# A change to a kernel

A Trainium2 kernel in raw Bass. Each change is traced through the code before it is run; then its result is given, and at the end why.

## The inputs

The reference program's inputs, by name, type and shape:

~~~text
x: float32 [3125, 256]
src: int32 [50000]
dst: int32 [50000]
edge_attr_64: float32 [50000, 64]
L0_gnn_W1: float32 [64, 256]
L0_gnn_b1: float32 [256]
L0_gnn_W2: float32 [256, 256]
L0_gnn_b2: float32 [256]
L0_gnn_U1: float32 [512, 256]
L0_gnn_c1: float32 [256]
L0_gnn_U2: float32 [256, 256]
L0_gnn_c2: float32 [256]
L0_mix_wq: float32 [256, 256]
L0_mix_wk: float32 [256, 256]
L0_mix_wv: float32 [256, 256]
L0_mix_wo: float32 [256, 256]
L0_mix_bo: float32 [256]
L0_mix_ln_k_g: float32 [64]
L0_mix_ln_k_b: float32 [64]
L0_mix_ln_v_g: float32 [64]
L0_mix_ln_v_b: float32 [64]
L0_ffn_gate_w: float32 [256, 16]
L0_ffn_gate_b: float32 [16]
L0_ffn_w1: float32 [16, 256, 512]
L0_ffn_w2: float32 [16, 256, 512]
L0_ffn_w3: float32 [16, 512, 256]
~~~

## The kernel

This version passes the check below. Parts that the changes do not touch are left out, as marked.

~~~python
import concourse.bass as bass
import concourse.mybir as mybir
from contextlib import ExitStack
f32 = mybir.dt.float32
f32r = mybir.dt.float32r
bf16 = mybir.dt.bfloat16
i32 = mybir.dt.int32
ALU = mybir.AluOpType
ACT = mybir.ActivationFunctionType
X = mybir.AxisListType.X
P = 128
N, D, E, RB = 3125, 256, 50000, 64
DC = D // P
# ... lines 14 to 25 left out
HEADS, HD = 4, 64
# ... lines 27 to 72 left out
def gps_layer(nc, x_d, src_d, dst_d, first_d, rbf_d, W1_d, b1_d, W2_d, b2_d, U1_d, c1_d, U2_d, c2_d,
# ... lines 74 to 78 left out
    with ctx:
# ... lines 80 to 85 left out
        before = sb("before", [P, P])
# ... lines 87 to 100 left out
        wkv = sb("wkv", [P, DC, 2 * D])
# ... lines 102 to 116 left out
        v_p = sb("v_p", [P, DC * 8])
        M = wkv[:, :, 0:D]
# ... lines 119 to 199 left out
        tB = [marks(mem, at, (b - a) * 2 * NS).rearrange("p (n v w) -> p n v w", v=2, w=NS)
              for (mem, at), a, b in zip(((flat3(U1), 0), (flat3(h1f), 0), (flat3(wkv), 0), (big, EV + 4608)),
# ... lines 202 to 226 left out
        s_wkv = sem("wkv_in")
        s_cen = sem("wkv_centred")
# ... lines 229 to 235 left out
        s_dve = sem("vector_steps")
        s_wsum = sem("wkv_heads_summed")
# ... lines 238 to 330 left out
        def _(sp):
            def row(ap, n, parts=P):
                return ap.rearrange("(a n) -> a n", a=1).to_broadcast([parts, n])
# ... lines 334 to 338 left out
            sp.dma_start(basei[:, :], first_d.to_broadcast([P, NG])).then_inc(s_edge, 16)
            sp.dma_start(srcs[:, :], src_d).then_inc(s_src, 16)
            params = [
# ... lines 342 to 345 left out
                (kgb[:, 0, 0:HD], row(kg_d, HD)), (kgb[:, 0, HD:P], row(kg_d, HD)),
                (kgb[:, 1, 0:HD], row(kb_d, HD)), (kgb[:, 1, HD:P], row(kb_d, HD)),
                (vgb[0:HD, 0:1], vg_d.rearrange("(n a) -> n a", a=1)),
                (vgb[HD:P, 0:1], vg_d.rearrange("(n a) -> n a", a=1)),
                (vgb[0:HD, 1:2], vb_d.rearrange("(n a) -> n a", a=1)),
                (vgb[HD:P, 1:2], vb_d.rearrange("(n a) -> n a", a=1)),
# ... lines 352 to 372 left out
            def store_xn2(t):
                sp.wait_ge(s_xn2, t + 1)
                sp.dma_start(xn2_d[t * P:(t + 1) * P, 0:D], xn[t % XN2B]).then_inc(s_xn2st[t % XN2B], 16)
            for v in range(NB):
                for t in range(*XN2AT.get(v, (0, 0))):
                    store_xn2(t)
                for t0, end in CHUNKS:
                    if (end - 1) // 2 == v:
                        sp.wait_ge(s_x1, v + 3)
                        full = min(end, NT - 1)
                        sp.dma_start(out_d[t0 * P:full * P, :].rearrange("(t p) d -> p t d", p=P), x[:, t0:full, :])\
                            .then_inc(s_acc, 16)
                        if end == NT:
                            sp.dma_start(out_d[full * P:N, :], x[0:LAST, full, :]).then_inc(s_acc, 16)
            for t in range(*CHUNKS[-1]):
                store_xn2(t)
            sp.wait_ge(s_wt, 1)
            sp.dma_start(xn2_d[:, D:XW].rearrange("(t p) k -> p t k", p=P), wts).then_inc(s_wst, 16)
            sp.wait_ge(s_texp, 1)
            def load_w(i, p, first=False):
                e = sp.value_load(texp[0:1, ds(i, 1)], min_val=0, max_val=NX - 1)
                for r in range(3):
                    if not first:
                        sp.wait_ge(s_wlo[r], i - 1)
                    if r < 2:
                        for m, w_d in enumerate((w1_d, w2_d)):
                            sp.dma_start(wst[r][p][:, 2 * m:2 * m + 2, :],
                                         w_d[ds(e, 1), :, r * SB:(r + 1) * SB].rearrange("e (c p) h -> p (e c) h", p=P))\
                                .then_inc(s_win[r][p], 16)
                    else:
                        sp.dma_start(wst[r][p], w3_d[ds(e, 1), :, :].rearrange("e (c p) h -> p (e c) h", p=P))\
                            .then_inc(s_win[r][p], 16)
            load_w(0, 0, True)
            load_w(1, 1, True)
            sp.wait_ge(s_texp, 2)
            end = last_pair(sp, lastp)
            with sp.Fori(1, CAPB // 2) as j:
                with sp.If(end > j - 1):
                    load_w(j * 2, 0)
                    load_w(j * 2 + 1, 1)
            for p in range(2):
                sp.wait_ge(s_yst[p], 32 * end + 32)
            sp.sem_inc(s_out, 1)
            sp.wait_ge(s_out, 1)
        @block.gpsimd
        def _(pool):
            made = [0]
            def link(ins):
                made[0] += 1
                ins.then_inc(s_pc, 1)
                pool.wait_ge(s_pc, made[0])
            pool.memset(x[:, NT - 1, :], 0.0).then_inc(s_xpad, 1)
            link(pool.memset(ident[:, :], 0.0))
            link(pool.affine_select(out=ident[:, :], in_=ident[:, :], compare_op=ALU.not_equal, fill=1.0,
                                    base=0, pattern=[[-1, P]], channel_multiplier=1))
            link(pool.memset(ones[:, :], 1.0))
            link(pool.affine_select(out=before[:, :], in_=ones[:, :], compare_op=ALU.is_gt, fill=0.0,
                                    base=0, pattern=[[1, P]], channel_multiplier=-1))
            link(pool.iota(iota[:, :], [[1, FW]], base=0, channel_multiplier=0,
                           allow_small_or_imprecise_dtypes=True))
            link(pool.iota(tile_of[:, :, :], [[1, NT], [0, 2]], base=0, channel_multiplier=0,
                           allow_small_or_imprecise_dtypes=True))
            link(pool.iota(row_of[:, :], [[1, 2]], base=1, channel_multiplier=2,
                           allow_small_or_imprecise_dtypes=True))
            link(pool.affine_select(out=valid[:, :], in_=ones[:, 0:1], compare_op=ALU.is_gt, fill=0.0,
                                    base=LAST, pattern=[[0, 1]], channel_multiplier=-1))
            for p in range(2):
                link(pool.memset(khs[p][:, :, P:P + 2], 1.0))
            link(pool.iota(spare[:, :], [[0, CAPB], [P, SB // P]], base=NP, channel_multiplier=1,
                           allow_small_or_imprecise_dtypes=True))
            pool.sem_inc(s_const, 1)
            def low(halves, of):
                return pool.tensor_tensor(halves[1], of, halves[0].bitcast(f32), ALU.subtract)
            def add_biases(t):
                pool.wait_ge(s_xn, t + 1)
                pool.tensor_tensor(x[:, t, :], x[:, t, :], cb[:, 0, :], ALU.add).then_inc(s_xcb, 1)
            def scale_v(t):
                pool.wait_ge(s_kvr, t + 1)
                pool.wait_ge(s_khp, t + 1)
                pool.tensor_tensor(vhs[t % 2].rearrange("p (h d) -> p h d", d=HD),
# ... lines 453 to 464 stand in the diff
                pool.tensor_copy(dstf[:, :], dsti)
                link(pool.tensor_copy(basef[:, :], basei[:, :]))
                link(pool.tensor_scalar(basef[:, :], basef[:, :], 0.0, float(AW - W), ALU.max, ALU.min))
                pool.tensor_copy(basei[:, :], basef[:, :])
                link(pool.tensor_tensor(g(rel[:, :]), g(dstf[:, :]),
                                        basef[:, :].unsqueeze(2).to_broadcast([P, NG, ET]), ALU.subtract))
                pool.tensor_scalar(cover, rel[:, :], 0.0, None, ALU.is_ge)
                link(pool.tensor_scalar(below, rel[:, :], float(W), None, ALU.is_lt))
                link(pool.tensor_tensor(cover, cover, below, ALU.mult))
            def edges_left():
                link(pool.tensor_scalar(dstf[:, :], dstf[:, :], 1.0, None, ALU.add))
                link(pool.tensor_tensor(cover, dstf[:, :], cover, ALU.mult))
                link(pool.tensor_tensor(dstf[:, :], dstf[:, :], cover, ALU.subtract))
                link(pool.tensor_scalar(dstf[:, :], dstf[:, :], -1.0, None, ALU.add))
# ... lines 479 to 485 stand in the diff
            edges_left()
            for t in range(NT):
                scale_v(t)
                add_biases(t)
            for p in range(XB):
                pool.wait_ge(s_xnst[p], 16 * ((NT + XB - 1 - p) // XB))
            pool.wait_ge(s_src, 16)
            def edges(n0):
                for i in range(NG):
                    pool.wait_ge(s_msg, n0 + max(i + 1, HB))
                    if type(n0) is not int:
                        pool.sem_inc(s_turn, 1)
                    for s in range(ET):
                        col = i * ET + s
                        pool.indirect_dma_start(hg[i % HB][:, s, :], None, xn_d[:, :],
                                                bass.IndirectOffsetOnAxis(srcs[:, col:col + 1], 0))\
                            .then_inc(s_hg[i % HB], 16)
            pool.wait_ge(s_kh, NT)
            pool.wait_ge(s_flag, 1)
            left = pool.value_load(flag[0:1, 0:1], min_val=0, max_val=E)
            edges(0)
            with pool.If(left > 0):
                with pool.Fori(0, NW) as w:
                    edges((w + 1) * NG)
            def node_low(v, q, n=2):
                for k, (halves, src) in enumerate(((xns[q], xnT), (ags[q], agg))):
                    pool.wait_ge(s_nhi, v * 2 + k + 1)
                    last = low([h[:, :, 0:n * P] for h in halves], src[:, :, ds(v * 2 * P, n * P)])
                last.then_inc(s_nlo, 1)
            def silu_low(v, q, n=2):
                pool.wait_ge(s_shi, v + 1)
                low([h[:, :, 0:n * P] for h in sts[q]], sst[q][:, :, 0:n * P]).then_inc(s_slo, 1)
            pool.sem_inc(s_slo, 2)
            for k in range(2):
                for q in range(2):
                    pool.wait_ge(s_nhi, 2 * k + q + 1)
                    low((xns, ags)[k][q], (xnT, agg)[k][:, :, q * 2 * P:(q + 1) * 2 * P])\
                        .then_inc((s_nxl, s_nlo)[k], 1)
            silu_low(0, 0)
            node_low(2, 0)
            with pool.Fori(0, NB // 2 - 2) as j:
                silu_low(j * 2 + 1, 1)
                node_low(j * 2 + 3, 1)
                silu_low(j * 2 + 2, 0)
                node_low(j * 2 + 4, 0)
            silu_low(NB - 4, 1)
            node_low(NB - 2, 1)
            silu_low(NB - 3, 0)
            node_low(NB - 1, 0, 1)
            silu_low(NB - 2, 1)
            silu_low(NB - 1, 0, 1)
            for p in range(XN2B):
                pool.wait_ge(s_xn2st[p], 16 * ((NT + XN2B - 1 - p) // XN2B))
            pool.wait_ge(s_wst, 16)
            pool.wait_ge(s_tabi, 1)
            def gather_slots(i, p):
                pool.wait_ge(s_xsp, i + 1)
                pool.wait_ge(s_wsl, i + 1)
                if type(i) is int and i < 4:
                    at = tab[:, 2 * i:2 * i + 2]
                    pool.sem_inc(s_sidx, 1)
                else:
                    at = idx[p][:, 0:2]
                    pool.tensor_copy(at, tab[:, ds(i * 2, 2)]).then_inc(s_sidx, 1)
                    pool.wait_ge(s_tabi, 1)
                    pool.wait_ge(s_sidx, i + 1)
                for s in range(2):
                    pool.indirect_dma_start(xs[p][:, s, :], None, xn2_d[:, :],
                                            bass.IndirectOffsetOnAxis(at[:, s:s + 1], 0)).then_inc(s_xs[p], 16)
            def scatter_slots(i, jp, p):
                pool.wait_ge(s_tabi, 2)
                pool.tensor_copy(idx[p][:, 2:4], dest[:, ds(i * 2, 2)]).then_inc(s_didx, 1)
                pool.wait_ge(s_tabi, 2)
                pool.wait_ge(s_y, i + 3)
                if not (type(i) is int and i == 0):
                    pool.wait_ge(s_yst[1 - p], (jp + p) * 32)
                pool.wait_ge(s_didx, i + 3)
                pool.sem_inc(s_turn, 1)
                for s in range(2):
                    pool.indirect_dma_start(out_d[:, :], bass.IndirectOffsetOnAxis(idx[p][:, 2 + s:3 + s], 0),
                                            ys[p][:, s, :], None, bounds_check=N - 1, oob_is_err=False,
                                            compute_op=ALU.add).then_inc(s_yst[p], 16)
            pool.sem_inc(s_didx, 2)
            for i in range(4):
                gather_slots(i, i % 2)
            pool.wait_ge(s_texp, 2)
            end = last_pair(pool, lastp)
            pool.wait_ge(s_acc, 16 * (len(CHUNKS) + 1))
            gather_slots(4, 0)
            scatter_slots(0, 0, 0)
            gather_slots(5, 1)
            scatter_slots(1, 0, 1)
            with pool.Fori(3, CAPB // 2) as j:
                with pool.If(end > j - 1):
                    gather_slots(j * 2, 0)
                    scatter_slots(j * 2 - 4, j - 2, 0)
                    gather_slots(j * 2 + 1, 1)
                    scatter_slots(j * 2 - 3, j - 2, 1)
            for k in range(2):
                scatter_slots(end * 2 - 2 + 2 * k, end - 1 + k, 0)
                scatter_slots(end * 2 - 1 + 2 * k, end - 1 + k, 1)
        @block.scalar
        def _(act):
            def row(ap, n, parts=P):
                return ap.rearrange("(a n) -> a n", a=1).to_broadcast([parts, n])
            act.dma_start(wkv[:, :, :], wkvT_d.rearrange("(c p) n -> p c n", p=P)).then_inc(s_wkv, 16)
            act.dma_start(cb[:, 0, :], row(c2_d, D)).then_inc(s_cb, 16)
            act.dma_start(cb[:, 1, :], row(bo_d, D)).then_inc(s_cb, 16)
            act.sem_inc(s_kvd, 2)
            def copy_xt(t):
                act.wait_ge(s_tp, t + 3)
                act.copy(xnT[:, :, t * P:(t + 1) * P], ps[:, t % 2, 0:D].rearrange("p (c q) -> p c q", c=DC))\
                    .then_inc(s_xt, 1)
            def drain_kv(t):
                act.wait_ge(s_kv, t + 3)
                act.copy(kvc[:, t, :], ps[:, 2 + t % 2, :])
                act.wait_ge(s_sq, t + 1)
                act.activation(sq[t % 2], ps[:, 2 + t % 2, :], ACT.Square, scale=1.0 / 8).then_inc(s_kvd, 1)
            def clear(u):
                a, b = u * 2 * D, min((u + 1) * 2 * D, EV)
                if a >= EV:
                    return
                act.wait_ge(s_kh, u + 1)
                act.wait_ge(s_vh, u + 1)
# ... lines 610 to 615 stand in the diff
                if t + 2 < NT:
                    copy_xt(t + 2)
                drain_kv(t)
                if t > KLAG:
                    clear(t - KLAG - 1)
            act.wait_ge(s_par, 16 * NPAR)
            for dst, src in ((W1s[0], W1[:, :]), (W2s[0], W2[:, :, :])):
                act.copy(dst, src).then_inc(s_whi, 1)
            act.sem_inc(s_silu, 4)
            act.wait_ge(s_sq, NT + 2)
            def edges(n0, h0):
                def rbf_high(i, j, p):
                    act.wait_ge(s_rbf[p], (h0 + j + 1) * 16)
                    act.wait_ge(s_w1, (n0 + i) * 2 + 2)
                    act.copy(rbs[p], rbf[p][:, :]).then_inc(s_rhi, 1)
                def silu(i, p):
                    act.wait_ge(s_hlo, n0 + i + 1)
                    for m in range(DC):
                        act.wait_ge(s_w1, (n0 + i) * 2 + 5 + m)
                        act.activation(h1f[:, m, :], ps[:, m, :], ACT.Silu, bias=b1[:, m:m + 1]).then_inc(s_silu, 1)
                    act.wait_ge(s_w2, (n0 + i) * 2 + 2)
                    act.wait_ge(s_silu, (n0 + i) * 2 + 6)
                    act.copy(h1s[p][0], h1f[:, :, :]).then_inc(s_hhi, 1)
                def tanh(i, p):
                    act.wait_ge(s_zb, (n0 + i) * 2 + 6)
                    act.activation(th[p], th[p], ACT.Tanh, scale=0.5).then_inc(s_th, 1)
                rbf_high(0, 0, 0)
                rbf_high(1, 0, 1)
                silu(0, 0)
                rbf_high(2, 1, 0)
                silu(1, 1)
                rbf_high(3, 1, 1)
                def pair(j):
                    silu(j * 2 + 2, 0)
                    tanh(j * 2, 0)
                    rbf_high(j * 2 + 4, j + 2, 0)
                    silu(j * 2 + 3, 1)
                    tanh(j * 2 + 1, 1)
                    rbf_high(j * 2 + 5, j + 2, 1)
                def pair_cast(j):
                    pair(j)
                    if type(n0) is int and 6 <= j < 9:
                        act.wait_ge(s_mv, 3)
                        dst, src = ((U1s[0], U1[:, :, :]), (UMs[0][:, 0:DC, :], U2[:, :, :]),
                                    (UMs[0][:, DC:2 * DC, :], M))[j - 6]
                        act.copy(dst, src).then_inc(s_uhi, 1)
                steps(act, n0, 0, NG // 2 - 2, pair_cast)
                silu(NG - 2, 0)
                tanh(NG - 4, 0)
                silu(NG - 1, 1)
                tanh(NG - 3, 1)
                tanh(NG - 2, 0)
                tanh(NG - 1, 1)
            act.wait_ge(s_flag, 1)
            left = act.value_load(flag[0:1, 0:1], min_val=0, max_val=E)
            edges(0, 0)
            with act.If(left > 0):
                with act.Fori(0, NW) as w:
                    edges((w + 1) * NG, (w + 1) * (NG // 2))
            act.sem_inc(s_us, 2)
            def node_high(v, q, n=2, parts=(0, 1)):
                act.wait_ge(s_ux, v + 1)
                for k in parts:
                    act.copy((xns, ags)[k][q][0][:, :, 0:n * P], (xnT, agg)[k][:, :, ds(v * 2 * P, n * P)])\
                        .then_inc(s_nhi, 1)
            def u1_silu(v, q, n=2):
                act.wait_ge(s_u1, v + 1)
                act.wait_ge(s_slo, v + 1)
                for m in range(DC):
                    last = act.activation(sst[q][:, m, 0:n * P], ps[:, q, m * 2 * P:m * 2 * P + n * P], ACT.Silu,
                                          bias=c1[:, m:m + 1])
                last.then_inc(s_us, 1)
                act.wait_ge(s_us, v + 3)
                act.wait_ge(s_uo, v + 1)
                act.copy(sts[q][0][:, :, 0:n * P], sst[q][:, :, 0:n * P]).then_inc(s_shi, 1)
            def copy_xt2(t, i, bank):
                act.wait_ge(s_tp2, t + 3)
                if i < 2:
                    act.wait_ge(s_lg, NT - 2 if t == NT - 1 else t + 1)
                act.copy(xt2[i], ps[:, bank, 0:D].rearrange("p (c q) -> p c q", c=DC)).then_inc(s_xt2, 1)
# ... lines 696 to 698 left out
            def xn2(t):
# ... lines 700 to 703 left out
                act.activation(xn[t % XN2B], x[:, t, :], ACT.Identity, scale=rstd[:, t:t + 1], bias=nmr[:, t:t + 1])                    .then_inc(s_xn2, 1)
# ... lines 705 to 814 left out
                with act.If(end > j):
                    block_steps(j * 2, j, 0, j)
                    block_steps(j * 2 + 1, j, 1, j + 1)
            block_steps(end * 2, end, 0, end)
            block_steps(end * 2 + 1, end, 1, end + 1, last=True)
            copy_y(end * 2 + 1, end, 1)
        @block.vector
        def _(dve):
            made = [0]
            def link(ins):
                made[0] = made[0] + 1
                ins.then_inc(s_dve, 1)
                dve.wait_ge(s_dve, made[0])
            def rsqrt(y, v, a, b):
                link(dve.tensor_scalar(a.bitcast(i32), v.bitcast(i32), 1, None, ALU.arith_shift_right))
                link(dve.tensor_scalar(y.bitcast(i32), a.bitcast(i32), -1.0, MAGIC, ALU.mult, ALU.add))
                for _ in range(3):
                    link(dve.tensor_tensor(a, y, y, ALU.mult))
                    link(dve.scalar_tensor_tensor(b, a, -0.5, v, ALU.mult, ALU.mult))
                    link(dve.scalar_tensor_tensor(y, b, 1.5, y, ALU.add, ALU.mult))
            def layer_stats(t, n):
                q = slice(t, t + n)
                v = v_c[:, 0:n]
                link(dve.tensor_scalar(v, mv[:, q, 1], EPS, None, ALU.add))
                rsqrt(rstd[:, q], v, v_a[:, 0:n], v_b[:, 0:n])
            def stats(t):
                return dve.bn_stats(st6[:, t, :], x[:, t, :])
            def moments(t):
                return dve.bn_aggr(mv[:, t, :], st6[:, t, :])
            def make_xn(t, nb, ready, stored, used):
                if t >= nb:
                    dve.wait_ge(stored[t % nb], t // nb * 16)
                    dve.wait_ge(used, t - nb + 3)
                dve.tensor_scalar(xn[t % nb], x[:, t, :], mv[:, t, 0:1], rstd[:, t:t + 1],
                                  ALU.subtract, ALU.mult).then_inc(ready, 1)
            def sum_sq(t, p):
                dve.wait_ge(s_kvd, t + 3)
                dve.tensor_reduce(ssq[:, t * 8:t * 8 + 8], sq[p].rearrange("p (h d) -> p h d", d=HD), X, ALU.add)\
                    .then_inc(s_sq, 1)
            def kv_batch(k):
                a, b = KVCUT[k], KVCUT[k + 1]
                return a, b, kvr[:, a * 8:b * 8], r_v[:, 0:(b - a) * 8], r_u[:, 0:(b - a) * 8], r_w[:, 0:(b - a) * 8]
            def kv_seed(k):
                a, b, y, v, u, w = kv_batch(k)
                dve.wait_ge(s_sq, b + 2)
                link(dve.tensor_scalar(v, ssq[:, a * 8:b * 8], EPS, None, ALU.add))
                link(dve.tensor_scalar(u.bitcast(i32), v.bitcast(i32), 1, None, ALU.arith_shift_right))
                link(dve.tensor_scalar(y.bitcast(i32), u.bitcast(i32), -1.0, MAGIC, ALU.mult, ALU.add))
            def kv_step(k, i):
                a, b, y, v, u, w = kv_batch(k)
                link(dve.tensor_tensor(u, y, y, ALU.mult))
                link(dve.scalar_tensor_tensor(w, u, -0.5, v, ALU.mult, ALU.mult))
                link(dve.scalar_tensor_tensor(y, w, 1.5, y, ALU.add, ALU.mult))
                if i == 2:
                    dve.sem_inc(s_kvr, b - a)
            def scale_k(t, p):
                dve.wait_ge(s_kvr, t + 1)
                dve.wait_ge(s_khp, t + 1)
                dve.tensor_tensor(khs[p][:, :, 0:P].rearrange("p j (h d) -> p j h d", d=HD),
                                  kvc[:, t, 0:D].rearrange("p (j h d) -> p j h d", j=2, d=HD),
                                  kvr[:, t * 8:t * 8 + 4].rearrange("p (j h) -> p j h", j=2).unsqueeze(3)
                                  .to_broadcast([P, 2, 2, HD]), ALU.mult).then_inc(s_kh, 1)
            def rbf_low(n0, i, p):
                dve.wait_ge(s_rhi, n0 + i + 1)
                q = slice(RB, P)
                dve.tensor_tensor(rbs[p][q, :], rbf[p][q, :], rbs[p][q, :].bitcast(f32), ALU.subtract)\
                    .then_inc(s_rlo, 1)
            def h1_low(n0, i, p):
                dve.wait_ge(s_hhi, n0 + i + 1)
                dve.tensor_tensor(h1s[p][1], h1f[:, :, :], h1s[p][0].bitcast(f32), ALU.subtract).then_inc(s_hlo, 1)
            dve.sem_inc(s_sq, 2)
            dve.sem_inc(s_rlo, 2)
            dve.sem_inc(s_hlo, 1)
            dve.sem_inc(s_zb, 4)
            dve.sem_inc(s_msg, HB)
            dve.sem_inc(s_agg, 2)
            dve.wait_ge(s_const, 1)
            def get_x(t):
                if t in XCUT:
                    dve.wait_ge(s_x[XCUT.index(t)], 16)
                return stats(t)
# ... lines 896 to 903 stand in the diff
            link(last)
            layer_stats(0, 4)
            for t in range(3):
                make_xn(t, XB, s_xn, s_xnst, s_tp)
            def weights_low():
                dve.wait_ge(s_whi, 2)
                dve.tensor_tensor(W1s[1], W1[:, :], W1s[0].bitcast(f32), ALU.subtract)
                dve.tensor_tensor(W2s[1], W2[:, :, :], W2s[0].bitcast(f32), ALU.subtract).then_inc(s_wlow, 1)
            def rows(a, b):
                for u in range(a, b):
                    last = get_x(u)
                link(last)
                for u in range(a, b):
                    last = moments(u)
                link(last)
            for t in range(NT + KLAG):
                if t + 3 < NT:
                    if t + 3 == 4:
                        layer_stats(4, 6)
                    if t + 3 == 10:
                        layer_stats(10, NT - 10)
                    make_xn(t + 3, XB, s_xn, s_xnst, s_tp)
                if t == 0:
                    rows(4, 10)
                if 2 <= t < NT + 2:
                    sum_sq(t - 2, t % 2)
                if t >= 5 and t - 1 in KVCUT:
                    kv_seed(KVCUT.index(t - 1) - 1)
                for i in range(3):
                    if t - 1 - i in KVCUT[1:]:
                        kv_step(KVCUT.index(t - 1 - i) - 1, i)
                if t >= KLAG:
                    scale_k(t - KLAG, (t - KLAG) % 2)
                if 1 <= t < 7:
                    rows(10 + 5 * (t - 1) // 2, 10 + 5 * t // 2)
                if t == 14:
                    dve.wait_ge(s_left, 1)
                    dve.tensor_reduce(left_p[:, :], cover, X, ALU.add).then_inc(s_cov, 1)
                if t == 19:
                    dve.wait_ge(s_cov, 2)
                    dve.tensor_copy(flag[:, :], ps[:, 7, 0:1]).then_inc(s_flag, 1)
                if t == NT + 3:
                    weights_low()
                if t == NT + 5:
                    rbf_low(0, 0, 0)
                    rbf_low(0, 1, 1)
            h1_low(0, 0, 0)
            def mix_kv():
                dve.wait_ge(s_kh, NT)
                dve.wait_ge(s_vh, NT)
                link(dve.memset(kvt, 0.0))
                dve.wait_ge(s_mx, 1)
                both = lambda ap: ap.unsqueeze(1).to_broadcast([P, DC, P])
                dve.tensor_copy(kv_s, ps[:, 4:6, P:P + 1].rearrange("p c n -> p (c n)"))
                dve.tensor_tensor(kv_t, ps[:, 4:6, 0:P], both(kgb[:, 0, :]), ALU.mult)
                link(dve.tensor_tensor(kv_r, ps[:, 6, 0:D].rearrange("p (c n) -> p c n", c=DC), both(kgb[:, 0, :]), ALU.mult))
                for c in range(DC):
                    dve.scalar_tensor_tensor(kv_t[:, c, :], kgb[:, 1, :], kv_s[:, c:c + 1], kv_t[:, c, :], ALU.mult, ALU.add)
                link(dve.scalar_tensor_tensor(kv_r, both(kgb[:, 1, :]), float(N), kv_r, ALU.mult, ALU.add))
                link(dve.tensor_scalar(kv_t, kv_t, vgb[:, 0:1], None, ALU.mult))
                for c in range(DC):
                    for h in range(2):
                        q = slice(h * HD, (h + 1) * HD)
                        last = dve.scalar_tensor_tensor(kvt[q, c, q], kv_r[q, c, q], vgb[q, 1:2], kv_t[q, c, q],
                                                        ALU.mult, ALU.add)
                link(last)
                dve.sem_inc(s_mv, 1)
            def mix_a1():
                dve.wait_ge(s_mx, 2)
                link(dve.tensor_copy(A1, ps[:, 4, :].rearrange("p (c n) -> p c n", c=DC)))
                dve.sem_inc(s_mv, 1)
            def mix_m():
                dve.wait_ge(s_mx, 3)
                link(dve.tensor_scalar(M, ps[:, 5, :].rearrange("p (c n) -> p c n", c=DC), 1.0 / N, None, ALU.mult))
                for c in range(DC):
                    q = slice(c * P, (c + 1) * P)
                    link(dve.tensor_tensor(M[:, c, q], M[:, c, q], ident[:, :], ALU.add))
                dve.sem_inc(s_mv, 1)
                dve.wait_ge(s_aggz, 1)
            def update_low(k):
                dve.wait_ge(s_uhi, (1, 1, 2, 3)[k])
# ... lines 985 to 988 left out
                dve.tensor_tensor(halves[1], of, halves[0].bitcast(f32), ALU.subtract).then_inc(s_ulo, 1)
            def edges(n0, w0, w_n, base, rel_t, mix=(nothing, nothing, nothing)):
                def bias(i, p):
                    dve.wait_ge(s_w2, (n0 + i) * 2 + 6)
                    dve.tensor_tensor(th[p].rearrange("p (b s) d -> p b (s d)", b=2), ps[:, 2 + 4 * p:4 + 4 * p, :],
                                      b2bc[:, :, :].rearrange("p s d -> p (s d)").unsqueeze(1)
                                      .to_broadcast([P, 2, 2 * D]), ALU.add).then_inc(s_zb, 2)
                def onehot(i, p):
                    dve.wait_ge(s_sc, n0 + i + 1)
                    dve.tensor_tensor(oh[p][:, :, 0:w_n], iota[:, 0:w_n].unsqueeze(1).to_broadcast([P, ET, w_n]),
                                      rel_t[:, ds(i * ET, ET)].unsqueeze(2).to_broadcast([P, ET, w_n]), ALU.is_equal)
# ... lines 1000 to 1013 left out
                def step(i, h, p, before=3, after=3):
                    bias(i, p)
# ... lines 1016 to 1053 left out
            with dve.If(left > 0):
                with dve.Fori(0, NW) as w:
                    edges((w + 1) * NG, w + 1, FW, lambda i: w * FW, dstf)
                    dve.tensor_scalar(dstf[:, :], dstf[:, :], float(FW), None, ALU.subtract).then_inc(s_cov, 1)
# ... lines 1058 to 1066 left out
            def top(a, b, k):
                q, n = slice(a, b), b - a
                shape = [P, n, NX]
                io = iota[:, 0:NX].unsqueeze(1).to_broadcast(shape)
                eq = t_a[:, 0:n, :]
                if k == 0:
                    dve.wait_ge(s_lgc, b + 2)
                    link(dve.tensor_tensor(lg[:, q, :], lg[:, q, :], gb[:, :].unsqueeze(1).to_broadcast(shape), ALU.add))
# ... lines 1075 to 1077 left out
                link(dve.tensor_reduce(m, lg[:, q, :], X, ALU.max))
                link(dve.tensor_tensor(eq, lg[:, q, :], m.unsqueeze(2).to_broadcast(shape), ALU.is_equal))
                link(dve.scalar_tensor_tensor(eq, eq, -float(NX), io, ALU.mult, ALU.add))
                link(dve.tensor_reduce(v_a[:, 0:n], eq, X, ALU.min))
                link(dve.tensor_tensor(ohk[:, q, k, :], eq, v_a[:, 0:n].unsqueeze(2).to_broadcast(shape), ALU.is_equal))
# ... lines 1083 to 1098 left out
            def picked(r):
# ... lines 1100 to 1104 left out
                link(dve.tensor_tensor(t_b[:, a:b, :, :], ohk[:, a:b, :, :],
                                       of.unsqueeze(2).to_broadcast([P, n, 2, NX]), ALU.mult))
                dve.sem_inc(s_rk, 1)
            def ranks(r):
                a, b = RCUT[r], RCUT[r + 1]
                link(dve.tensor_reduce(hsel[:, a:b, :], t_b[:, a:b, :, :], X, ALU.add))
# ... lines 1111 to 1113 left out
            def low_marks(c):
                a, b = TCUT[c], TCUT[c + 1]
                shape = [P, b - a, P]
                for k in range(2):
                    last = dve.tensor_tensor(tA[k][:, a:b, :], iota[:, 0:P].unsqueeze(1).to_broadcast(shape),
                                             slo[:, a:b, k].unsqueeze(2).to_broadcast(shape), ALU.is_equal)
# ... lines 1120 to 1161 left out
            link(dve.tensor_tensor(exw[:, :], tops[:, 1, :], tops[:, 0, :], ALU.subtract))
# ... lines 1163 to 1173 left out
            link(dve.tensor_tensor(off, cend, c_e, ALU.subtract))
            def experts(a, b):
                shape = [P, b - a, NX]
                link(dve.tensor_tensor(tcmp[:, a:b, :], cend.unsqueeze(1).to_broadcast(shape),
                                       iota[:, a:b].unsqueeze(2).to_broadcast(shape), ALU.is_le))
                link(dve.tensor_reduce(texp_f[:, a:b], tcmp[:, a:b, :], X, ALU.add))
                link(dve.tensor_scalar(texp[:, a:b], texp_f[:, a:b], float(NX - 1), None, ALU.min))
                dve.sem_inc(s_texp, 1)
            def places(a, b):
                n = 2 * (b - a)
                each = lambda ap: ap[:, a:b, :, :].rearrange("p t k e -> p (t k) e")
                link(dve.tensor_tensor(each(t_b), each(ohk), off.unsqueeze(1).to_broadcast([P, n, NX]), ALU.mult))
                link(dve.tensor_reduce(hsel[:, a:b, :], t_b[:, a:b, :, :], X, ALU.add))
                link(dve.scalar_tensor_tensor(hif[:, a:b, :], hsel[:, a:b, :], float(SB // P), shi[:, a:b, :],
                                              ALU.mult, ALU.add))
            def over(ap, c, shape):
                return ap[:, TCUT[c]:TCUT[c + 1], :].rearrange("p t k -> p (t k)").unsqueeze(2).to_broadcast(shape)
            def high_marks(c):
                shape = [P, 2 * (TCUT[c + 1] - TCUT[c]), NS]
                link(dve.tensor_tensor(tE[c], iota[:, 0:NS].unsqueeze(1).to_broadcast(shape), over(hif, c, shape),
# ... lines 1194 to 1228 left out
            def w_low(r, i, p, to=None):
                halves = ws[r if to is None else to]
                dve.wait_ge(s_wh[r], i + 1)
                dve.tensor_tensor(halves[1], wst[r][p], halves[0].bitcast(f32), ALU.subtract).then_inc(s_wlo[r], 1)
            def slots_low(i, p):
                dve.wait_ge(s_xhi, i + 1)
                dve.tensor_tensor(xTs[p][1], ps[:, 7, :].rearrange("p (c q) -> p c q", c=DC),
                                  xTs[p][0].bitcast(f32), ALU.subtract).then_inc(s_xlo, 1)
            def slot_weights(i, p):
# ... lines 1238 to 1240 left out
                dve.tensor_reduce(wslot[:, ds(i * 2, 2)], w_own, X, ALU.add).then_inc(s_wsl, 1)
# ... lines 1242 to 1246 left out
            def hidden_low(i, p, q):
                dve.wait_ge(s_hdh, i * 2 + q + 1)
                h = slice(2 * q, 2 * q + 2)
                dve.tensor_tensor(hids[p][1][:, h, :], hidf[q], hids[p][0][:, h, :].bitcast(f32), ALU.subtract)\
# ... lines 1251 to 1264 left out
            link(dve.tensor_tensor(row, row, spare[:, :], ALU.subtract))
# ... lines 1266 to 1280 left out
        def _(pe):
# ... lines 1282 to 1295 left out
            def project(t):
                pe.wait_ge(s_xt, t + 1)
                pe.wait_ge(s_kvd, t + 1)
                for c in range(DC):
                    last = mm(ps[:, 2 + t % 2, :], xnT[:, c, t * P:(t + 1) * P], wkv[:, c, :],
# ... lines 1301 to 1312 left out
            pe.wait_ge(s_cen, 1)
# ... lines 1314 to 1603 left out
~~~

## The check

Each version is built for the chip and then run in the instruction-level simulator with its race detector on. The run must end, and the outputs must be finite and agree with the reference within bounds. A version can fail by a data race, a semaphore race, a deadlock, NaN or inf, wrong values, a read of memory that it has not written, or a refusal by the build. The simulator fills memory that was never written with NaN and refuses most reads of bytes that still belong to an earlier tile.

## Change 1, to the kernel above

~~~diff
--- before.py
+++ after.py
@@ -453,12 +453,6 @@
                                    kvc[:, t, D:2 * D].rearrange("p (h d) -> p h d", d=HD),
                                    kvr[:, t * 8 + 4:t * 8 + 8].unsqueeze(2).to_broadcast([P, 4, HD]), ALU.mult)\
                     .then_inc(s_vh, 1)
-            def centre_wkv():
-                pool.wait_ge(s_wsum, 1)
-                heads = wkv[:, :, :].rearrange("p c (h d) -> p (c h) d", d=HD)
-                link(pool.tensor_scalar(v_p[:, :], v_p[:, :], 1.0 / HD, None, ALU.mult))
-                pool.tensor_tensor(heads, heads, v_p[:, :].unsqueeze(2).to_broadcast([P, DC * 8, HD]), ALU.subtract)\
-                    .then_inc(s_cen, 1)
             def edge_tables():
                 pool.wait_ge(s_edge, 32)
                 g = lambda ap: ap.rearrange("p (g s) -> p g s", s=ET)
@@ -479,7 +473,6 @@
                 pool.tensor_scalar(cover, dstf[:, :], 0.0, None, ALU.is_ge)
                 link(pool.tensor_scalar(below, dstf[:, :], float(N), None, ALU.is_lt))
                 pool.tensor_tensor(cover, cover, below, ALU.mult).then_inc(s_left, 1)
-            centre_wkv()
             pool.wait_ge(s_cb, 32)
             link(pool.tensor_tensor(cb[:, 0, :], cb[:, 0, :], cb[:, 1, :], ALU.add))
             edge_tables()
@@ -610,6 +603,14 @@
                 last = act.copy(big[:, a:b], before[:, 0:1].to_broadcast([P, b - a]))
                 if b == EV:
                     last.then_inc(s_aggz, 1)
+            def centre_wkv():
+                act.wait_ge(s_wsum, 1)
+                for c in range(DC):
+                    for h in range(8):
+                        head = wkv[:, c, h * HD:(h + 1) * HD]
+                        last = act.activation(head, head, ACT.Identity, bias=v_p[:, c * 8 + h:c * 8 + h + 1])
+                last.then_inc(s_cen, 1)
+            centre_wkv()
             copy_xt(0)
             copy_xt(1)
             for t in range(NT):
@@ -896,8 +897,9 @@
             for t in range(4):
                 last = get_x(t)
             dve.wait_ge(s_wkv, 16)
-            dve.tensor_reduce(v_p[:, :], wkv[:, :, :].rearrange("p c (h d) -> p (c h) d", d=HD), X, ALU.add)\
-                .then_inc(s_wsum, 1)
+            link(dve.tensor_reduce(v_p[:, :], wkv[:, :, :].rearrange("p c (h d) -> p (c h) d", d=HD), X, ALU.add))
+            link(dve.tensor_scalar(v_p[:, :], v_p[:, :], -1.0 / HD, None, ALU.mult))
+            dve.sem_inc(s_wsum, 1)
             link(last)
             for t in range(4):
                 last = moments(t)
~~~

### Trace

1. The diff, hunk by hunk.
 - Hunk 453: removes the gpsimd `centre_wkv`. That takes out a wait on `s_wsum`, a linked scale of `v_p` by 1/64, and an in-place subtract on `wkv` incrementing `s_cen`.
 - Hunk 479: removes the gpsimd call. The next line there is `pool.wait_ge(s_cb, 32)`.
 - Hunk 610: adds a scalar-engine `centre_wkv`. It waits on `s_wsum`, runs 16 Identity activations over [128, 64] slices of `wkv` with bias columns of `v_p`, increments `s_cen` on the last one, and is called before `copy_xt(0)`.
 - Hunk 896: the vector reduce into `v_p` is now linked through `s_dve`. A linked scale by -1/64 follows, then `dve.sem_inc(s_wsum, 1)`. The old `link(last)` stays after them.

2. Removed gpsimd block. `link` there counts with its own `made` list and `s_pc`, so one link fewer lowers both the increments and the awaited values. `pool.wait_ge(s_wsum, 1)` leaves with the block. The next gpsimd work, `cb[:, 0, :]` plus `cb[:, 1, :]`, has its own wait on `s_cb` and touches neither `wkv` nor `v_p`. Nothing printed afterwards on that queue relies on the removed wait.

3. Indices of the new activations. `v_p` is [128, 16], as `DC * 8` with DC = 2. The view `"p c (h d) -> p (c h) d"` with d = 64 puts head h of chunk c at column c*8+h.
 - First trip: c=0, h=0, slice 0:64, bias column 0.
 - Middle: c=1, h=0, slice 0:64 of chunk 1, bias column 8.
 - Last: c=1, h=7, slice 448:512, bias column 15.

 These agree with the reduce's order. The value is x*1 + (-sum/64), the same centring as before.

4. Legality. The Trainium skill says an ACTIVATE computes func(scale*in+bias) with a per-partition [128,1] pointer bias. `ACT.Identity` with tile biases already appears in `xn2`, and the bias here is a [128,1] column. Input equals output element for element, and the 16 slices are disjoint, so no activation depends on another's output. Operands close as legal.

5. Does `s_cen` on only the last activation cover all 16? They sit consecutively on ScalarE, whose queue is strict FIFO, and the increment is attached to the final one. The PE waits `pe.wait_ge(s_cen, 1)` once. That count still comes from a single increment, so no counting error is found.

6. Could moving the wait to ScalarE close a cycle? The load of `wkv` is issued by `act.dma_start(wkv[:, :, :], ...)` before the wait. The vector side needs `s_const`, the x loads and `s_wkv`. On the printed gpsimd lines, `s_const` follows memsets, iotas and selects, with no wait on ScalarE work. `s_wsum` is therefore reachable before `copy_xt(0)`, and no cycle appears.

7. Vector hunk, in emitted order. The start has no earlier `link` call executed: the preceding executed lines are `sem_inc` calls, `dve.wait_ge(s_const, 1)` and the four `get_x`. So `made[0]` is 0.
 - `bn_stats` for t = 0, 1, 2, 3; `last` names the one for t=3.
 - wait `s_wkv` >= 16.
 - reduce into `v_p`, with `s_dve` +1; wait `s_dve` >= 1.
 - `tensor_scalar` reading and writing `v_p`, with `s_dve` +1; wait `s_dve` >= 2.
 - `s_wsum` +1.
 - `link(last)`: `made[0]` becomes 3, wait `s_dve` >= 3.

8. Where does the third increment sit? `link` does `ins.then_inc(s_dve, 1)` on the instruction it is given, and `last` is the t=3 `bn_stats`, emitted before the reduce. Python reaches that call late, but the increment belongs to the early instruction. Real arrivals on this in-order engine are therefore:
 - `bn_stats` completes: `s_dve` = 1.
 - reduce completes: `s_dve` = 2.
 - `tensor_scalar` completes: `s_dve` = 3.

 Every wait value is one short of what its author needs.

9. Does the wait for 1 still protect the scale? It is met by `bn_stats` alone, which may finish while the DMA wait is pending, before the reduce has even started. Then `tensor_scalar(v_p, v_p, -1.0/HD, ...)` follows the reduce's write of the same 16 columns with no wait on the reduce. The Trainium skill warns that VectorE's DRAIN does not make a same-engine read-after-write safe and that a semaphore is needed. The read of `v_p` is thus unordered with its writer, and so is the write over it.

10. Could anything else order the two? No instruction stands between them except the wait already met. `s_wkv` concerns the DMA only. The suspicion does not close.

11. The second wait, for 2, is met by `bn_stats` plus reduce. `dve.sem_inc(s_wsum, 1)` is a separate increment, not attached to the scale, and may fire while the scale is in flight. ScalarE then passes `act.wait_ge(s_wsum, 1)` and reads `v_p[:, c*8+h]` as bias against the unfinished scale's write. This is a second unordered pair, across engines. In contrast, the reduce's read of `wkv` is done at `s_dve` = 2, so ScalarE's in-place writes of `wkv` are ordered behind it.

12. In the old text the reduce carried only `s_wsum`, so `link(last)` awaited 1 and `bn_stats` supplied it. The misnumbering comes wholly from two links placed between `last` and its link. After the wait for 3 the total again equals `made[0]`, so later links count correctly and no hang arises.

13. Is this a semaphore race instead? All three increments come from one engine in program order, so which increment meets each threshold is fixed: `bn_stats` always supplies the first. The waits are deterministic but too weak, so what remains unordered is the access to `v_p`.

14. Ranking. The reduce-to-scale pair on `v_p` comes first and is unordered on every schedule; the scale-to-ScalarE pair follows. Wrong centring values would be only a later consequence. The forecast is that the race detector reports a data race on `v_p` at the vector engine's scale.

Verdict before the run: it fails with a data race (chance of passing: 4 in 100).

### Result

The version failed with a data race.

~~~text
RaceCondition: Single-core race (core 0)
READ(v_p) without proper synchronization with prior op WRITE(v_p) which is DVE instruction #5, but this READ is only synchronized with DVE instructions through #4.
Prior Instruction I-6475 : DVE TensorReduce wait:S[wkv_in]>=16 out=[dt.float32@v_p_set:[[16, 128], [1, 16]]] in=[dt.float32@wkv_set:[[1024, 128], [64, 16], [1, 64]]] op=AluOpType.add axis=AxisListType.X  update:S[vector_steps]++1
Current Instruction I-6477 : DVE TensorScalarPtr wait:S[vector_steps]>=1 out=[dt.float32@v_p_set:[[16, 128], [1, 16]]] in=[dt.float32@v_p_set:[[16, 128], [1, 16]], -0.015625] op0=AluOpType.mult reverse0=False op1=AluOpType.bypass reverse1=False apply_transpose=False is_tensor_scalar_addr=False is_scalar_tensor_tensor=False is_tensor_tensor_scan=False negate_second_output=False  update:S[vector_steps]++1
~~~

## Trying a fix

Steps 8 and 9 found this: the DVE TensorScalarPtr on `v_p` waits `vector_steps` >= 1, which `bn_stats` meets, so it is synchronized only through #4, not TensorReduce #5. `link(last)` must precede both new links, which also cures step 11's early `s_wsum`.

~~~diff
--- before.py
+++ after.py
@@ -897,9 +897,9 @@
             for t in range(4):
                 last = get_x(t)
+            link(last)
             dve.wait_ge(s_wkv, 16)
             link(dve.tensor_reduce(v_p[:, :], wkv[:, :, :].rearrange("p c (h d) -> p (c h) d", d=HD), X, ALU.add))
             link(dve.tensor_scalar(v_p[:, :], v_p[:, :], -1.0 / HD, None, ALU.mult))
             dve.sem_inc(s_wsum, 1)
-            link(last)
             for t in range(4):
                 last = moments(t)
~~~

With `link(last)` first, `bn_stats`, the reduce and the scale supply counts 1, 2 and 3, and each is awaited before the next. `s_wsum` then follows the finished scale, so the bias reads are ordered. The total stays 3, and the `moments` calls still follow the wait for `bn_stats`. No new wait depends on ScalarE or GpSimd. The remaining risk is an ordering in left-out lines that the moved centring disturbs, which the first fault may have hidden. Chance of passing: 86 in 100.

The patched version passed the check.

The run confirms that attaching `bn_stats` first cures the fault, with all of the change kept; it was not run on a chip. The reduce now starts only after the t=3 `bn_stats` has completed, so the patch gives up any overlap of those two. The run does not test the scale-to-ScalarE pair alone. The other printed `link(last)` calls have no other link between the emission of `last` and the call, so none needs mending.

## Why change 1 failed

A counted wait covers an instruction only if the count cannot be reached before that instruction is done: it must need that instruction's own increment, or one ordered after its completion, such as that attached to a later compute instruction (not a separate `sem_inc`) on the same in-order engine. The Trainium skill's VectorE page says that the DRAIN does not make a same-engine read-after-write safe, so a chip is exposed to stale `v_p` columns too. Before the change, the reduce carried `s_wsum` itself, gpsimd waited for it before scaling, and `link(last)` was the first link.

The trace in hindsight. Step 8's order of arrivals and step 9 decided it, and the run of the failing version bore them out.

Step 8's "Every wait value is one short of what its author needs" is false for one of three. The waits ask for 1, 2 and 3, while the reduce needs 2, the scale 3 and `bn_stats` 1. The third wait is more than enough.

The second pair, the scale against ScalarE's bias read, is not in the message, so no run shows it. The patched version orders it by waiting for 3 before `s_wsum` rises. The legality and cycle questions of steps 4 and 6 are settled for the simulator by the pass.

To carry over. When counted links are inserted between an instruction's emission and the later link call that attaches its increment, recount which instruction supplies each value; an early instruction linked late makes the waits in between too weak.
